# Filler matmuls on the tensor engine to hold its clock across two idle stretches: before the first attention scores and before the expert blocks

A Trainium2 kernel in raw Bass, reviewed for correctness before it was run.

## The reference

~~~python
import numpy as np
import jax
import jax.numpy as jnp
def _softmax(x, axis=-1):
    return jax.nn.softmax(x, axis=axis)
def _gelu(x):
    return jax.nn.gelu(x, approximate=True)
def _silu(x):
    return jax.nn.silu(x)
def _sigmoid(x):
    return jax.nn.sigmoid(x)
def _layernorm(x, axis=-1, eps=1e-05):
    m = jnp.mean(x, axis=axis, keepdims=True)
    v = jnp.var(x, axis=axis, keepdims=True)
    return (x - m) / jnp.sqrt(v + eps)
def _scatter_add(tgt, idx, src, axis=0):
    return tgt.at[idx].add(src)
def _segment_sum(src, seg, n):
    return jax.ops.segment_sum(src, seg, n)
kernel_name = 'mk_xattn_ffn_d2_seqx_r8_4cc5ed'
def setup_inputs(seed: int=0):
    np.random.seed(seed)
    _w = jnp.asarray
    def _rec_inputs():
        import jax
        import jax.numpy as jnp
        _rk = jax.random.key(seed)
        x = -0.0002928 + 1 * jax.random.normal(jax.random.fold_in(_rk, 1), (32, 128, 128), jnp.float32)
        _lenS = 128 - jax.random.randint(jax.random.fold_in(_rk, 7), (32,), 0, max(1, 128 // 4) + 1, jnp.int32)
        _lenS2 = 128 - jax.random.randint(jax.random.fold_in(_rk, 8), (32,), 0, max(1, 128 // 4) + 1, jnp.int32)
        _ctx_1024P = jax.random.normal(jax.random.fold_in(_rk, 11), (32, 16, 128), jnp.float32)
        _ctx_1024c = jax.random.dirichlet(jax.random.fold_in(_rk, 511), 0.3 * jnp.ones((16,), jnp.float32), (32, 128))
        _ctx_1024t = jnp.einsum('bsk,bkd->bsd', _ctx_1024c, _ctx_1024P)
        _ctx_1024t = _ctx_1024t * jax.lax.rsqrt(jnp.mean(jnp.square(_ctx_1024t)) + 1e-12) * 0.953939
        ctx_1024 = -1.39393e-06 + 0.999914 * (_ctx_1024t + 0.3 * jax.random.normal(jax.random.fold_in(_rk, 611), (32, 128, 128), jnp.float32))
        _validS = jnp.arange(128)[None, :] < _lenS[:, None]
        _validS2 = jnp.arange(128)[None, :] < _lenS2[:, None]
        _causal = jnp.tril(jnp.ones((128, 128), dtype=bool))
        mask_BxSxS2_ik1 = jnp.where(jnp.broadcast_to(_validS2[:, None, :], (32, 128, 128)), 1, 0).astype(jnp.int32)
        return (x, ctx_1024, mask_BxSxS2_ik1)
    x, ctx_1024, mask_BxSxS2_ik1 = _rec_inputs()
    def _L0_xattn_setup():
        import jax, jax.numpy as jnp
        import numpy as np
        import math
        D_MODEL = 128
        N_HEADS = 16
        D_K = D_MODEL // N_HEADS
        ROPE_BASE = 10000.0
        def rope_cos_sin(seq_len, d_k, base=ROPE_BASE, dtype=jnp.float32):
            inv_freq = 1.0 / base ** (jnp.arange(0, d_k, 2, dtype=dtype) / d_k)
            pos = jnp.arange(seq_len, dtype=dtype)
            freqs = jnp.outer(pos, inv_freq)
            return (jnp.cos(freqs), jnp.sin(freqs))
        def apply_rope(x, cos, sin):
            x1 = x[..., 0::2]
            x2 = x[..., 1::2]
            c = cos[None, None]
            s = sin[None, None]
            r1 = x1 * c - x2 * s
            r2 = x1 * s + x2 * c
            return jnp.stack([r1, r2], axis=-1).reshape(x.shape)
        key = jax.random.key(seed)
        ks = jax.random.split(key, 7)
        B, T = (2, 256)
        scale = 1.0 / math.sqrt(D_MODEL)
        return {'query': jax.random.normal(ks[0], (B, T, D_MODEL), jnp.float32), 'key': jax.random.normal(ks[1], (B, T, D_MODEL), jnp.float32), 'value': jax.random.normal(ks[2], (B, T, D_MODEL), jnp.float32), 'Wq': jax.random.normal(ks[3], (D_MODEL, D_MODEL), jnp.float32) * scale, 'Wk': jax.random.normal(ks[4], (D_MODEL, D_MODEL), jnp.float32) * scale, 'Wv': jax.random.normal(ks[5], (D_MODEL, D_MODEL), jnp.float32) * scale, 'Wo': jax.random.normal(ks[6], (D_MODEL, D_MODEL), jnp.float32) * scale}
    _L0_xattn_all = _L0_xattn_setup()
    _L0_xattn_in = {k: v for k, v in _L0_xattn_all.items() if k in ('Wq', 'Wk', 'Wv', 'Wo')}
    del _L0_xattn_all
    def _L0_ffn_setup():
        import jax, jax.numpy as jnp
        import numpy as np
        EPS = 1e-05
        def _quantize(W):
            gamma = jnp.mean(jnp.abs(W))
            return jnp.clip(jnp.round(W / (gamma + EPS)), -1.0, 1.0)
        key = jax.random.key(seed)
        k_x, k_w1, k_b1, k_w2, k_b2 = jax.random.split(key, 5)
        n_embd = 128
        d_ff = 4 * n_embd
        B, S = (4, 512)
        bound1 = 1.0 / np.sqrt(n_embd)
        bound2 = 1.0 / np.sqrt(d_ff)
        x = jax.random.normal(k_x, (B, S, n_embd), dtype=jnp.float32)
        W1 = jax.random.uniform(k_w1, (d_ff, n_embd), jnp.float32, -bound1, bound1)
        b1 = jax.random.uniform(k_b1, (d_ff,), jnp.float32, -bound1, bound1)
        W2 = jax.random.uniform(k_w2, (n_embd, d_ff), jnp.float32, -bound2, bound2)
        b2 = jax.random.uniform(k_b2, (n_embd,), jnp.float32, -bound2, bound2)
        return {'x': x, 'W1': W1, 'b1': b1, 'W2': W2, 'b2': b2}
    _L0_ffn_all = _L0_ffn_setup()
    _L0_ffn_in = {k: v for k, v in _L0_ffn_all.items() if k in ('W1', 'b1', 'W2', 'b2')}
    del _L0_ffn_all
    def _L1_xattn_setup():
        import jax, jax.numpy as jnp
        import numpy as np
        E = 128
        HQ = 16
        HK = 4
        D = E // HQ
        G = HQ // HK
        KVE = D * HK
        B = 2
        N = 256
        LN_EPS = 1e-05
        def _xavier(k, fan_out, fan_in):
            std = np.sqrt(2.0 / (fan_in + fan_out)).astype(np.float32)
            return jax.random.normal(k, (fan_out, fan_in), jnp.float32) * std
        key = jax.random.key(seed)
        ks = jax.random.split(key, 8)
        return {'query': jax.random.normal(ks[0], (B, N, E), jnp.float32), 'key': jax.random.normal(ks[1], (B, N, E), jnp.float32), 'value': jax.random.normal(ks[2], (B, N, E), jnp.float32), 'adj': jax.random.randint(ks[3], (B, N, N), 0, 2, jnp.int32), 'Wq': _xavier(ks[4], E, E), 'bq': jnp.zeros((E,), jnp.float32), 'Wk': _xavier(ks[5], KVE, E), 'bk': jnp.zeros((KVE,), jnp.float32), 'Wv': _xavier(ks[6], KVE, E), 'bv': jnp.zeros((KVE,), jnp.float32), 'Wo': _xavier(ks[7], E, E), 'bo': jnp.zeros((E,), jnp.float32), 'ln_g': jnp.ones((E,), jnp.float32), 'ln_b': jnp.zeros((E,), jnp.float32)}
    _L1_xattn_all = _L1_xattn_setup()
    _L1_xattn_in = {k: v for k, v in _L1_xattn_all.items() if k in ('Wq', 'bq', 'Wk', 'bk', 'Wv', 'bv', 'Wo', 'bo', 'ln_g', 'ln_b')}
    del _L1_xattn_all
    def _L1_ffn_setup():
        import jax, jax.numpy as jnp
        import numpy as np
        NUM_EXPERTS = 8
        IN_FEATURES = 128
        HIDDEN_FEATURES = 512
        GATE_DIM = 16
        EPS = 0.0001
        key = jax.random.key(seed)
        ks = jax.random.split(key, 7)
        hidden_states = jax.random.normal(ks[0], (1, 256, IN_FEATURES), dtype=jnp.float32)
        wg_red = jax.random.normal(ks[1], (GATE_DIM, IN_FEATURES), dtype=jnp.float32) * 0.02
        wg = jax.random.normal(ks[2], (NUM_EXPERTS, GATE_DIM), dtype=jnp.float32)
        w1 = jax.random.uniform(ks[3], (NUM_EXPERTS, IN_FEATURES, HIDDEN_FEATURES), dtype=jnp.float32)
        b1 = jax.random.uniform(ks[4], (NUM_EXPERTS, HIDDEN_FEATURES), dtype=jnp.float32)
        w2 = jax.random.uniform(ks[5], (NUM_EXPERTS, HIDDEN_FEATURES, IN_FEATURES), dtype=jnp.float32)
        b2 = jax.random.uniform(ks[6], (NUM_EXPERTS, IN_FEATURES), dtype=jnp.float32)
        return {'hidden_states': hidden_states, 'wg_red': wg_red, 'wg': wg, 'w1': w1, 'b1': b1, 'w2': w2, 'b2': b2}
    _L1_ffn_all = _L1_ffn_setup()
    _L1_ffn_in = {k: v for k, v in _L1_ffn_all.items() if k in ('wg_red', 'wg', 'w1', 'b1', 'w2', 'b2')}
    del _L1_ffn_all
    return {'x': x, 'ctx_1024': ctx_1024, 'mask_BxSxS2_ik1': mask_BxSxS2_ik1, 'L0_xattn_Wq': _L0_xattn_in['Wq'], 'L0_xattn_Wk': _L0_xattn_in['Wk'], 'L0_xattn_Wv': _L0_xattn_in['Wv'], 'L0_xattn_Wo': _L0_xattn_in['Wo'], 'L0_ffn_W1': _L0_ffn_in['W1'], 'L0_ffn_b1': _L0_ffn_in['b1'], 'L0_ffn_W2': _L0_ffn_in['W2'], 'L0_ffn_b2': _L0_ffn_in['b2'], 'L1_xattn_Wq': _L1_xattn_in['Wq'], 'L1_xattn_bq': _L1_xattn_in['bq'], 'L1_xattn_Wk': _L1_xattn_in['Wk'], 'L1_xattn_bk': _L1_xattn_in['bk'], 'L1_xattn_Wv': _L1_xattn_in['Wv'], 'L1_xattn_bv': _L1_xattn_in['bv'], 'L1_xattn_Wo': _L1_xattn_in['Wo'], 'L1_xattn_bo': _L1_xattn_in['bo'], 'L1_xattn_ln_g': _L1_xattn_in['ln_g'], 'L1_xattn_ln_b': _L1_xattn_in['ln_b'], 'L1_ffn_wg_red': _L1_ffn_in['wg_red'], 'L1_ffn_wg': _L1_ffn_in['wg'], 'L1_ffn_w1': _L1_ffn_in['w1'], 'L1_ffn_b1': _L1_ffn_in['b1'], 'L1_ffn_w2': _L1_ffn_in['w2'], 'L1_ffn_b2': _L1_ffn_in['b2']}
def reference(x, ctx_1024, mask_BxSxS2_ik1, L0_xattn_Wq, L0_xattn_Wk, L0_xattn_Wv, L0_xattn_Wo, L0_ffn_W1, L0_ffn_b1, L0_ffn_W2, L0_ffn_b2, L1_xattn_Wq, L1_xattn_bq, L1_xattn_Wk, L1_xattn_bk, L1_xattn_Wv, L1_xattn_bv, L1_xattn_Wo, L1_xattn_bo, L1_xattn_ln_g, L1_xattn_ln_b, L1_ffn_wg_red, L1_ffn_wg, L1_ffn_w1, L1_ffn_b1, L1_ffn_w2, L1_ffn_b2):
    import jax
    import jax.numpy as jnp
    def _L0_xattn_ref(query, key, value, Wq, Wk, Wv, Wo):
        import jax, jax.numpy as jnp
        import numpy as np
        import math
        D_MODEL = 128
        N_HEADS = 16
        D_K = D_MODEL // N_HEADS
        ROPE_BASE = 10000.0
        def rope_cos_sin(seq_len, d_k, base=ROPE_BASE, dtype=jnp.float32):
            inv_freq = 1.0 / base ** (jnp.arange(0, d_k, 2, dtype=dtype) / d_k)
            pos = jnp.arange(seq_len, dtype=dtype)
            freqs = jnp.outer(pos, inv_freq)
            return (jnp.cos(freqs), jnp.sin(freqs))
        def apply_rope(x, cos, sin):
            x1 = x[..., 0::2]
            x2 = x[..., 1::2]
            c = cos[None, None]
            s = sin[None, None]
            r1 = x1 * c - x2 * s
            r2 = x1 * s + x2 * c
            return jnp.stack([r1, r2], axis=-1).reshape(x.shape)
        B, Tq, _ = query.shape
        Tk = key.shape[1]
        Q = (query @ Wq.T).reshape(B, Tq, N_HEADS, D_K).transpose(0, 2, 1, 3)
        K = (key @ Wk.T).reshape(B, Tk, N_HEADS, D_K).transpose(0, 2, 1, 3)
        V = (value @ Wv.T).reshape(B, Tk, N_HEADS, D_K).transpose(0, 2, 1, 3)
        cos_q, sin_q = rope_cos_sin(Tq, D_K)
        cos_k, sin_k = rope_cos_sin(Tk, D_K)
        Q = apply_rope(Q, cos_q, sin_q)
        K = apply_rope(K, cos_k, sin_k)
        scores = jnp.einsum('bhqd,bhkd->bhqk', Q, K) / math.sqrt(D_K)
        attn = jax.nn.softmax(scores, axis=-1)
        out = jnp.einsum('bhqk,bhkd->bhqd', attn, V)
        out = out.transpose(0, 2, 1, 3).reshape(B, Tq, D_MODEL)
        return out @ Wo.T
    def _L0_ffn_ref(x, W1, b1, W2, b2):
        import jax, jax.numpy as jnp
        import numpy as np
        EPS = 1e-05
        def _quantize(W):
            gamma = jnp.mean(jnp.abs(W))
            return jnp.clip(jnp.round(W / (gamma + EPS)), -1.0, 1.0)
        Wq1 = _quantize(W1)
        Wq2 = _quantize(W2)
        h = jax.nn.relu(jnp.einsum('bsd,fd->bsf', x, Wq1) + b1)
        out = jnp.einsum('bsf,df->bsd', h, Wq2) + b2
        return out
    def _L1_xattn_ref(query, key, value, adj, Wq, bq, Wk, bk, Wv, bv, Wo, bo, ln_g, ln_b):
        import jax, jax.numpy as jnp
        import numpy as np
        E = 128
        HQ = 16
        HK = 4
        D = E // HQ
        G = HQ // HK
        KVE = D * HK
        B = 2
        N = 256
        LN_EPS = 1e-05
        def _xavier(k, fan_out, fan_in):
            std = np.sqrt(2.0 / (fan_in + fan_out)).astype(np.float32)
            return jax.random.normal(k, (fan_out, fan_in), jnp.float32) * std
        b, n, _ = query.shape
        q = query @ Wq.T + bq
        k = key @ Wk.T + bk
        v = value @ Wv.T + bv
        q = q.reshape(b, n, HQ, D).transpose(0, 2, 1, 3) / np.float32(np.sqrt(D))
        q = q.reshape(b, HK, G, n, D).transpose(0, 2, 1, 3, 4)
        k = k.reshape(b, n, HK, D).transpose(0, 2, 1, 3)
        v = v.reshape(b, n, HK, D).transpose(0, 2, 1, 3)
        sim = jnp.einsum('bghnd,bhsd->bghns', q, k)
        causal = jnp.tril(jnp.ones((n, n), bool))
        mask = causal[None, None, None, :, :] & (adj != 0)[:, None, None, :, :]
        neg = jnp.finfo(sim.dtype).min
        sim = jnp.where(mask, sim, neg)
        attn = jax.nn.softmax(sim, axis=-1)
        out = jnp.einsum('bghns,bhsd->bghnd', attn, v)
        out = out.transpose(0, 3, 2, 1, 4).reshape(b, n, E)
        mu = out.mean(-1, keepdims=True)
        var = jnp.mean(jnp.square(out - mu), -1, keepdims=True)
        out = (out - mu) / jnp.sqrt(var + LN_EPS) * ln_g + ln_b
        return out @ Wo.T + bo
    def _L1_ffn_ref(hidden_states, wg_red, wg, w1, b1, w2, b2):
        import jax, jax.numpy as jnp
        import numpy as np
        NUM_EXPERTS = 8
        IN_FEATURES = 128
        HIDDEN_FEATURES = 512
        GATE_DIM = 16
        EPS = 0.0001
        b, t, c = hidden_states.shape
        x = hidden_states.reshape(-1, c)
        xr = x @ wg_red.T
        wg_unit = wg / jnp.maximum(jnp.linalg.norm(wg, axis=1, keepdims=True), EPS)
        logits = xr @ wg_unit.T
        gates = jax.nn.softmax(logits, axis=1)
        indices_s = jnp.argmax(gates, axis=1)
        scores = jnp.max(gates, axis=1)
        E = wg.shape[0]
        out = jnp.zeros_like(x)
        for e in range(E):
            mask = (indices_s == e).astype(x.dtype)[:, None]
            h = jax.nn.gelu(x @ w1[e] + b1[e], approximate=False)
            out = out + mask * (h @ w2[e] + b2[e])
        out = out * scores[:, None]
        return out.reshape(b, t, c)
    x = x + _L0_xattn_ref(_layernorm(x, axis=-1), ctx_1024, ctx_1024, L0_xattn_Wq, L0_xattn_Wk, L0_xattn_Wv, L0_xattn_Wo)
    x = x + _L0_ffn_ref(_layernorm(x, axis=-1), L0_ffn_W1, L0_ffn_b1, L0_ffn_W2, L0_ffn_b2)
    x = x + _L1_xattn_ref(_layernorm(x, axis=-1), ctx_1024, ctx_1024, mask_BxSxS2_ik1, L1_xattn_Wq, L1_xattn_bq, L1_xattn_Wk, L1_xattn_bk, L1_xattn_Wv, L1_xattn_bv, L1_xattn_Wo, L1_xattn_bo, L1_xattn_ln_g, L1_xattn_ln_b)
    x = x + _L1_ffn_ref(_layernorm(x, axis=-1), L1_ffn_wg_red, L1_ffn_wg, L1_ffn_w1, L1_ffn_b1, L1_ffn_w2, L1_ffn_b2)
    return x
_drawn_inputs = setup_inputs
def setup_inputs(seed=0):
    import zlib
    import numpy as np
    out = dict(_drawn_inputs(seed))
    spreads = {'L1_xattn_bq': (0.0, 0.8),
     'L1_xattn_bk': (0.0, 0.8),
     'L1_xattn_bv': (0.0, 0.8),
     'L1_xattn_bo': (0.0, 0.8),
     'L1_xattn_ln_g': (1.0, 0.6),
     'L1_xattn_ln_b': (0.0, 0.8)}
    factors = {'L0_ffn_b1': 7.748,
     'L0_ffn_b2': 8.0,
     'L1_xattn_Wq': 8.0,
     'L1_xattn_Wk': 8.0,
     'L1_xattn_Wv': 5.888,
     'L1_xattn_Wo': 5.828,
     'L1_ffn_b1': 8.0,
     'L1_ffn_w2': 2.752,
     'L1_ffn_b2': 8.0}
    for name, (base, spread) in spreads.items():
        noise = np.random.default_rng([zlib.crc32(name.encode()), seed]).standard_normal(out[name].shape)
        drawn = base * np.exp(spread * noise) if base else spread * noise
        out[name] = jnp.asarray(drawn.astype(out[name].dtype))
    for name, factor in factors.items():
        out[name] = (out[name] * factor).astype(out[name].dtype)
    return out
~~~

## The kernel before

This version passed the check below.

Parts that the change does not touch are left out, as marked.

~~~python
from contextlib import ExitStack
from functools import partial
import numpy as np
import concourse.bass as bass
from concourse import mybir
ALU = mybir.AluOpType
ACT = mybir.ActivationFunctionType
AX = mybir.AxisListType
F32 = mybir.dt.float32
BF16 = mybir.dt.bfloat16
F16 = mybir.dt.float16
I32 = mybir.dt.int32
B, S, D = 32, 128, 128
HEADS, DK = 16, 8
KV1 = 4
FF = 512
FC = FF // 128
EXPERTS, GATE = 8, 16
QUARTERS = 4
HQ = HEADS // QUARTERS
PAIR = 2 * S
PAIRS = B // 2
BODY = 6
AHEAD = 8
START = -4
EARLY = 8
NB = (B - AHEAD) // BODY
QSLOT = (0, 0, 1, 0, 1, 2)
KSLOT = (0, 1, 0, 2, 1, 0)
SLOTS = len(QSLOT)
STRIDE = 8
MAXROW = SLOTS
TILE = 64
VW = DK + 1
VCOL = 32
HALF = VCOL // 2
GROUPS = ((0, 2), (2, 8), (8, 16), (16, 24), (24, 32))
SCALE = float(1.0 / np.sqrt(np.float32(DK)))
MASKED = -float(2.0 ** 100)
LN_EPS = 1e-5
RW = 2 * D + 4
SCORE_AT, TOKEN_AT = 2 * D, 2 * D + 1
TOKENS = B * S
BLOCKS = B + EXPERTS - 1
DUMMIES = BLOCKS - B
REGION = TOKENS + 128
TURNS = 3
LAST = B + 6
BIG_ROUND = 12582912.0
def build(nc, a, out):
    ctx = ExitStack()
    with ctx:
        def sb(name, shape, dt=F32):
            return ctx.enter_context(nc.sbuf_tensor(name, shape, dt))
        sems = {}
        def sem(name):
            if name not in sems:
                sems[name] = ctx.enter_context(nc.semaphore(name))
# ... lines 59 to 61 left out
        SCORE = ctx.enter_context(nc.psum_tensor("score", [128, 2, 512], F32))
        SCORET = ctx.enter_context(nc.psum_tensor("scoreT", [128, 2, 512], F32))
        bank = [SCORE[:, 0, :], SCORE[:, 1, :], SCORET[:, 0, :], SCORET[:, 1, :]]
        bank += [ctx.enter_context(nc.psum_tensor(f"bank{i}", [128, 512], F32)) for i in range(4, 8)]
        PVOUT = bank[4]
        MAXT = bank[7][:, 264:328].bitcast(BF16)
        XNT, VAL = bank[5][:, 0:PAIR], bank[5][:, PAIR:2 * PAIR]
        HEADED = bank[5][:, 0:HEADS * HALF]
        QK = bank[6]
        OUTT, OUTP, OUTX = bank[7][:, 0:128], bank[7][:, 136:264], bank[7][:, 128:264]
        SUMS, FOLD = bank[7][:, 328:330], bank[7][:, 376:512]
        RANKS = bank[4][:, 256:256 + 2 * EXPERTS]
        BASE = bank[6][:, PAIR:PAIR + 2 * EXPERTS]
        XR = sb("XR", [128, B, RW])
        X = XR[:, :, D:2 * D]
        LX = XR[:, :, D - EXPERTS:2 * D]
        LOGITS = XR[:, :, D - EXPERTS:D]
# ... lines 79 to 104 left out
        WGR = sb("WGR", [GATE, 128])
# ... lines 106 to 152 left out
        XA = [sb(f"XA{i}", [128, D])[:] for i in range(TURNS)]
        XB = [sb(f"XB{i}", [128, RW - D])[:] for i in range(TURNS)]
# ... lines 155 to 190 left out
        rows_d = nc.dram_tensor("expert_rows", [(EXPERTS + 1) * REGION, RW], F32, kind="Internal").ap()
# ... lines 192 to 214 left out
        X_CHUNKS = 4
        FIRST_LOADED, LOADED, EXPERTS_LOADED = 16 * len(first_loads), 16 * len(other_loads), 16 * len(expert_loads)
# ... lines 217 to 225 left out
        def run_early(step, p):
            if isinstance(p, int) and p >= PAIRS - EARLY:
                run(step, p - (PAIRS - EARLY) - AHEAD)
        def body_loop(eng, step, first=-AHEAD, before=None, end=B + 3):
            for t in range(first, BODY):
                if before and t in before:
# ... lines 232 to 267 left out
        def block_loop(eng, step, first, end):
            body["entered"] = False
            for j in range(first, 2 * TURNS):
                step(j, j % TURNS, j // TURNS + 1)
            body["entered"] = True
            with eng.Fori(1, BLOCKS // TURNS // 2) as i:
                for r in range(2 * TURNS):
                    step(i * (2 * TURNS) + r, r % TURNS, i * 2 + (r // TURNS + 1))
            body["entered"] = True
            for j in range(BLOCKS - TURNS, end):
                step(j, j % TURNS, j // TURNS + 1)
        block = ctx.enter_context(nc.Block())
        @block.sync
        def _(sp):
# ... lines 282 to 287 left out
            def attention(L):
# ... lines 289 to 307 left out
                def blank_max(k):
                    p, b = pair(k), turn(k)
                    if is_pair(p):
                        stack_free(p)
                        sp.dma_start(rows_of(Qs[b], MAXROW), nothing).then_inc(sem(f"stacked{L}{b}"), 16)
                def stack_both(k):
                    p, b = pair(k), turn(k)
                    if is_pair(p):
                        cut_q, cut_k = known(3 * (p + P0) + 3), known(3 * (p + P0) + 3)
                        sp.wait_ge(sem("q_pieces"), cut_q)
                        sp.wait_ge(sem("k_pieces"), cut_k)
                        for s in range(SLOTS):
                            sp.dma_start(rows_of(stack[b], s), both_pieces(b, s)).then_inc(sem(f"stacked{L}{b}"), 16)
                def max_rows(t, k):
                    if is_batch(t):
# ... lines 323 to 335 left out
            step = attention(0)
            for t in range(-AHEAD, START):
                run(step, t)
                if t == -AHEAD + 1:
# ... lines 340 to 344 left out
            sp.wait_ge(sem("zeros_set"), 1)
            body_loop(sp, step, START)
            for dst, src in expert_loads:
                sp.dma_start(dst, src).then_inc(sem("experts_loaded"), 16)
            sp.wait_ge(sem("zeros_set"), 1)
            sp.dma_start(rows_d[0:DUMMIES * 128, 0:2 * D].rearrange("(n p) w -> p n w", p=128),
                         zero.unsqueeze(1).broadcast_to([128, DUMMIES, 2 * D])).then_inc(sem("rows_blank"), 16)
            sp.dma_start(rows_d[0:DUMMIES * 128, 2 * D:RW], a["tails"][0:DUMMIES * 128]).then_inc(sem("rows_blank"), 16)
            sp.dma_start(blank[:, :, 2 * D:RW], a["tails"][DUMMIES * 128:].rearrange("(e p) w -> p e w", p=128)
                         ).then_inc(sem("tails_loaded"), 16)
            body_loop(sp, attention(1))
            sp.wait_ge(sem("tails_loaded"), 16)
            sp.wait_ge(sem("ends_ready"), 1)
# ... lines 358 to 370 left out
            sp.wait_ge(sem("rows_blank"), 16 * (2 + EXPERTS))
            sp.wait_ge(sem("scattered"), 16 * B)
            assert BLOCKS // TURNS % 2 == 1 and BLOCKS % TURNS == 0
            rows = {}
# ... lines 375 to 385 left out
        def _(pe):
            pe.wait_ge(sem("first_loaded"), FIRST_LOADED)
            def quantize_sums():
                pe.wait_ge(sem("abs_summed"), 2)
                nc.tensor.matmul(SUMS, ones[:], qred[:], start=True, stop=True).then_inc(sem("abs_total"), 1)
            def attention(L):
                T0, P0 = L * B, L * PAIRS
                n_kv = (HEADS, KV1)[L]
                m = n_kv * DK
                NORM = (2, 4)[L]
                WQ, WK, WV, WO = ((W0[:, 0, :], W0[:, 2, :], W0[:, 4, :], W0[:, 5, :]) if L == 0 else
# ... lines 397 to 406 left out
                def project_q(k, half):
                    p = pair(k)
                    if is_pair(p) and half <= 1 - L:
# ... lines 410 to 415 left out
                        mm = nc.tensor.matmul(QK[:, half * PAIR:(half + 1) * PAIR], W0[:, 1, :] if half else WQ, xnT[:],
                                              start=True, stop=True)
                        if half == 1 - L:
                            mm.then_inc(sem("q_projected"), 1)
                def base_logits(k):
                    p = pair(k)
                    if is_pair(p):
# ... lines 423 to 426 left out
                        for i in range(2):
                            nc.tensor.matmul(BASE[:, i * EXPERTS:(i + 1) * EXPERTS], xnT[:, i * S:(i + 1) * S], Wc[:],
                                             start=True, stop=True)
                def project_k(k, half):
                    p, b = pair(k), turn(k)
                    if is_pair(p) and half <= 1 - L:
# ... lines 433 to 439 left out
                        mm = nc.tensor.matmul(QK[:, half * PAIR:(half + 1) * PAIR], W0[:, 3, :] if half else WK, ctxT[b][:],
                                              start=True, stop=True)
                        if half == 1 - L:
                            mm.then_inc(sem("k_projected"), 1)
                def project_v(k, t):
                    p, b = pair(k), turn(k)
                    if is_pair(p):
# ... lines 447 to 450 left out
                        for h in range(2):
                            o = VAL[:, h * 128:h * 128 + m]
                            mm = nc.tensor.matmul(o, ctxT[b][:, h * S:(h + 1) * S], WV, start=True, stop=True)
                        mm.then_inc(sem("v_projected"), 1)
                def masks(out, of_stationary, of_moving):
                    for r in range(2):
                        nc.tensor.matmul(out[:, r, :].rearrange("p (h n) -> p h n", h=HQ), of_stationary,
                                         of_moving.unsqueeze(1).broadcast_to([128, HQ, 128]),
                                         start=True, stop=False, skip_group_check=True)
                def scores(t, half, k):
                    if not is_batch(t):
                        return
                    pb, tb = turn(k), k % 2
                    if half == 0:
                        pe.wait_ge(sem(f"stacked{L}{pb}"), 16 * (SLOTS + 1) * turns(k))
                        if L:
                            pe.wait_ge(sem("mask_made"), pair(k) + 1)
                    pe.wait_ge(sem("maxima"), count(2 * (t + T0) + half))
                    if L:
                        masks(SCORE, negI[:], mask[:, k % BODY, :])
                    for i in range(HQ):
                        h = half * HQ + i
                        kv = h if L == 0 else half
                        for r in range(2):
                            rows = slice(r * TILE, (r + 1) * TILE)
                            mm = nc.tensor.matmul(SCORE[:, r, i * 128:(i + 1) * 128], Qs[pb][rows, h, tb * S:(tb + 1) * S],
                                                  Ks[pb][rows, kv, tb * S:(tb + 1) * S],
                                                  start=(L == 0), stop=True, skip_group_check=bool(L))
                    mm.then_inc(sem("scores_ready"), 1)
                def scoresT(t, half, k):
# ... lines 481 to 486 left out
                    if L:
                        masks(SCORET, mask[:, k % BODY, :], negI[:])
                        for r in range(2):
                            rows = slice(r * TILE, (r + 1) * TILE)
                            mm = nc.tensor.matmul(SCORET[:, r, :].rearrange("p (h q) -> p h q", h=HQ),
                                                  Ks[pb][rows, half, tb * S:(tb + 1) * S],
                                                  Qs[pb][rows, half * HQ:(half + 1) * HQ, tb * S:(tb + 1) * S],
                                                  start=False, stop=True, skip_group_check=True)
                    else:
                        for i in range(HQ):
                            h = half * HQ + i
                            for r in range(2):
                                rows = slice(r * TILE, (r + 1) * TILE)
                                mm = nc.tensor.matmul(SCORET[:, r, i * 128:(i + 1) * 128], Ks[pb][rows, h, tb * S:(tb + 1) * S],
                                                      Qs[pb][rows, h, tb * S:(tb + 1) * S], start=True, stop=True)
                    mm.then_inc(sem("scoresT_ready"), 1)
                def pairs_before(p):
# ... lines 504 to 507 left out
                def pv(t, half, k):
# ... lines 509 to 516 left out
                    for r in range(2):
                        c = half * 2 + r
                        for i in range(HQ):
                            at = (packed_head(c, i) if L == 0 else c) * VCOL - r * HALF
                            mm = nc.tensor.matmul(PVOUT[VCOL * i:VCOL * (i + 1), half * 128:(half + 1) * 128],
# ... lines 522 to 535 left out
                def max_transpose(t):
                    if not isinstance(t, int) or t - 3 <= B:
                        pe.wait_ge(sem("attn_added"), count((t + T0) - 3))
                    if is_batch(t):
# ... lines 540 to 543 left out
                        nc.tensor.transpose(MAXT, negp[:].rearrange("p r d h -> p (r d h)"),
                                            eyeb[:]).then_inc(sem("negmax_transposed"), 1)
                def out_transpose(t):
                    if is_batch(t):
# ... lines 548 to 550 left out
                def out_project(t):
                    if is_batch(t):
                        if is_batch(t + 3):
                            pe.wait_ge(sem("negmaxT_ready"), t + T0 + 4)
                        pe.wait_ge(sem("outT_ready"), t + T0 + 1)
                        mm = nc.tensor.matmul(OUTX if L else OUTP, oT[:], WO, start=True, stop=True)
                        mm.then_inc(sem("out_projected"), 1)
                def ranks(k):
                    u, b = pair(k), turn(k)
                    if is_pair(u):
                        pe.wait_ge(sem("chosen_ready"), u + 1)
                        pe.wait_ge(sem("ranks_read"), count(u))
                        nc.tensor.matmul(RANKS, before[:], chosen[:, b, :, :].rearrange("p t e -> p (t e)"),
                                         start=True, stop=False, skip_group_check=True)
                        nc.tensor.matmul(RANKS[:, EXPERTS:], onesh[:], chosen[:, b, 0, :],
                                         start=False, stop=False, skip_group_check=True)
                        nc.tensor.matmul(RANKS.rearrange("p (t e) -> p t e", e=EXPERTS), onesh[:],
                                         sums[:, b:b + 1, :].broadcast_to([128, 2, EXPERTS]),
                                         start=False, stop=True, skip_group_check=True).then_inc(sem("ranked"), 1)
                def project(j, half):
                    if j % 2 == 0:
# ... lines 572 to 596 left out
            def ffn(early):
                def transposes(p, b):
                    if is_pair(p):
                        pe.wait_ge(sem("f_xn_ready"), 2 * p + 2)
                        pe.wait_ge(sem("f_xnT_ready"), count(p - 1))
                        for h in range(2):
                            mm = nc.tensor.transpose(bank[b][:, h * S:(h + 1) * S], fxn[:, b, h, :], eye[:])
                        mm.then_inc(sem("f_transposed"), 1)
                def up(p, b):
                    if is_pair(p):
                        pe.wait_ge(sem("f_xnT_ready"), p + 1)
                        for c in range(FC):
                            if c % 2 == 0:
                                pe.wait_ge(sem("f_relu"), count(FC * (p - 1) + c + 2))
                            mm = nc.tensor.matmul(bank[2 + c // 2][:, c % 2 * PAIR:(c % 2 + 1) * PAIR], F1[:, c * 128:(c + 1) * 128],
                                                  fxnT[:, b, :], start=True, stop=True)
                            if c % 2 == 1:
                                mm.then_inc(sem("f_up"), 1)
                def down(p, b):
                    pe.wait_ge(sem("f_relu"), FC * (p + 1))
                    for h in range(2):
                        pe.wait_ge(sem("f_added"), count(2 * p + h - 1))
                        for c in range(FC):
                            mm = nc.tensor.matmul(bank[(4, 7)[h]][:, 0:128], hT[:, b, c, h * S:(h + 1) * S], F2[:, c, :],
                                                  start=(c == 0), stop=(c == FC - 1))
                        mm.then_inc(sem("f_down"), 1)
                def step(p, b):
                    transposes(p + 2, b)
                    up(p + 1, 1 - b)
                    down(p, b)
                    run_early(early, p)
                def first_transposes():
                    pe.wait_ge(sem("maxima"), 2 * B)
                    transposes(0, 0)
                    transposes(1, 1)
                def first_up():
                    pe.wait_ge(sem("exp_done"), 2 * B)
                    pe.wait_ge(sem("quantized"), 2)
                    up(0, 0)
                def rest():
                    pe.wait_ge(sem("ln_folded"), 3)
                    pe.wait_ge(sem("attn_added"), B)
                    pair_loop(pe, step)
                    pe.wait_ge(sem("f_added"), 2 * PAIRS)
                return first_transposes, first_up, rest
            def counts():
                pe.wait_ge(sem("summed"), 2 * PAIRS)
                nc.tensor.matmul(bank[6][:, 0:EXPERTS], onesh[:], sums[:, PAIRS % TURNS, :], start=True, stop=True
                                 ).then_inc(sem("counted"), 1)
            def experts():
                def step(j, r, turn):
                    n1, n2 = (r + 1) % TURNS, (r + 2) % TURNS
                    if not isinstance(j, int) or j + 2 < BLOCKS:
                        pe.wait_ge(sem(f"xa_loaded{n2}"), 16 * (turn + (r + 2) // TURNS))
                        pe.wait_ge(sem("b_xT_ready"), count(j + 2))
                        nc.tensor.transpose(bank[0][:, 0:128], XA[n2], eye[:]).then_inc(sem("b_transposed"), 1)
                    if not isinstance(j, int) or 0 <= j + 1 < BLOCKS:
                        if isinstance(j, int) and j + 2 >= BLOCKS:
                            pe.wait_ge(sem("b_xT_ready"), j + 2)
                        pe.wait_ge(sem("b_picked"), count(j + 2))
                        for c in range(FC):
                            mm = nc.tensor.matmul(bank[1 + n1][:, c * 128:(c + 1) * 128], W1e[n1][:, c * 128:(c + 1) * 128], bxT[n1],
                                                  start=True, stop=True)
                        mm.then_inc(sem("b_up"), 1)
                    if not isinstance(j, int) or 0 <= j < BLOCKS:
                        e = pe.value_load(expert[0:1, bass.ds(j, 1)], min_val=0, max_val=EXPERTS - 1)
                        pe.wait_ge(sem("b_y_ready"), count(j + 1 - TURNS))
                        nc.tensor.matmul(bank[4 + r][:, 0:D], thrice[:], bpieces[:, bass.ds(e, 1), :].rearrange("p o n -> p (o n)"),
                                         start=True, stop=False)
                        pe.wait_ge(sem("b_gelu"), count(j + 1))
                        for c in range(FC):
                            mm = nc.tensor.matmul(bank[4 + r][:, 0:D], bhT[r][:, c * 128:(c + 1) * 128],
                                                  M2[:, bass.ds(e, 1), c:c + 1, :].rearrange("p o c n -> p (o c n)"),
                                                  start=False, stop=(c == FC - 1))
                        mm.then_inc(sem("b_down"), 1)
                pe.wait_ge(sem("biases_cut"), 1)
                block_loop(pe, step, -2, BLOCKS)
            step = attention(0)
            for t in range(-AHEAD, START):
                run(step, t)
            pe.wait_ge(sem("weights_loaded"), LOADED)
            def gate_turn():
                pe.wait_ge(sem("gate_unit"), 5)
                nc.tensor.transpose(FOLD[0:GATE, 0:EXPERTS], wgs[:, 1, :], eye[0:EXPERTS, 0:EXPERTS]).then_inc(sem("gate_T"), 1)
            def gate_through():
                pe.wait_ge(sem("gate_unitT"), 1)
                nc.tensor.matmul(FOLD[:, 0:EXPERTS], WGR[:], wgT[:], start=True, stop=True).then_inc(sem("gate_joined"), 1)
            def gate_sums():
                pe.wait_ge(sem("gate_plain"), 1)
                nc.tensor.matmul(FOLD[:, 0:EXPERTS], ones[:], Wcp[:], start=True, stop=True).then_inc(sem("gate_total"), 1)
            def gate_of_output():
                pe.wait_ge(sem("gate_centred"), 1)
                nc.tensor.matmul(FOLD[:, 0:EXPERTS], W1OT[:], Wc[:], start=True, stop=True).then_inc(sem("gate_output"), 1)
            def bias_through():
                pe.wait_ge(sem("ln_scaled"), 4)
                nc.tensor.matmul(FOLD, lnb[:], W1X[:], start=True, stop=False, skip_group_check=True)
                nc.tensor.matmul(FOLD[:, 0:EXPERTS], bob[:], Wc[:], start=False, stop=True, skip_group_check=True
                                 ).then_inc(sem("ln_summed"), 1)
            def column_sums():
                nc.tensor.matmul(FOLD, ones[:], W1G[:], start=True, stop=True).then_inc(sem("ln_summed"), 1)
            def sums_and_transposes():
                column_sums()
                first_transposes()
            early = attention(1)
            first_transposes, first_up, rest = ffn(early)
            body_loop(pe, step, START, {B - 7: quantize_sums, B - 5: gate_turn, B - 4: gate_through, B - 3: gate_sums,
                                        B - 2: gate_of_output, B - 1: bias_through, B: sums_and_transposes, B + 1: first_up})
            rest()
            body_loop(pe, early, EARLY - AHEAD, {B + 4: counts}, LAST)
            experts()
        @block.scalar
        def _(act):
            act.wait_ge(sem("ones_set"), 1)
            nc.scalar.activation(warm[:], ones[:, 0:1], ACT.Exp).then_inc(sem("warm"), 1)
            def attention(L):
                T0, P0 = L * B, L * PAIRS
                def evac_xnT(k):
                    p = pair(k)
                    if is_pair(p):
                        act.wait_ge(sem("xn_transposed"), p + P0 + 1)
                        act.wait_ge(sem("q_projected"), count(p + P0))
                        nc.scalar.copy(xnT[:], XNT).then_inc(sem("xnT_ready"), 1)
                def whole(k, which):
                    p = pair(k)
                    if is_pair(p):
                        nm = "qk"[which]
                        act.wait_ge(sem(f"{nm}_projected"), p + P0 + 1)
                        act.wait_ge(sem(f"{nm}_pieces"), count(3 * (p + P0)))
                        nc.scalar.activation(full[which][:], QK[:, 0:PAIR], ACT.Identity, bias=cols[:, which:which + 1]
                                             ).then_inc(sem(f"{nm}_full"), 1)
                def high(k, which):
                    p = pair(k)
                    if is_pair(p):
                        nm = "qk"[which]
                        act.wait_ge(sem(f"{nm}_full"), p + P0 + 1)
                        act.wait_ge(sem(f"stacked{L}{turn(k)}"), count(16 * (SLOTS + 1) * (turns(k) - 1)))
                        nc.scalar.copy(pieces[turn(k)][:, 3 * which, :], full[which][:]).then_inc(sem(f"{nm}_high"), 1)
                def values(k):
                    p = pair(k)
                    if is_pair(p):
                        n_kv = (HEADS, KV1)[L]
                        src = VAL.rearrange("p (b n) -> p b n", b=2)[:, :, 0:n_kv * DK]
                        j = k % BODY
                        act.wait_ge(sem("v_projected"), p + P0 + 1)
                        act.wait_ge(sem("pv_done"), count(4 * (p + P0) - 8))
                        nc.scalar.copy(Vc[:, j:j + 2, 0:n_kv * VCOL].rearrange("p b (h e) -> p b h e", e=VCOL)[:, :, :, 0:DK],
                                       src.rearrange("p b (h d) -> p b h d", d=DK)).then_inc(sem("v_ready"), 1)
                def exps(t, half):
                    if is_batch(t):
                        act.wait_ge(sem("scoresT_ready"), 2 * (t + T0) + half + 1)
                        act.wait_ge(sem("pv_done"), count(2 * (t + T0) + half - 1))
                        nc.scalar.activation(P32[:, half * 2:half * 2 + 2, :], SCORET[:], ACT.Exp, scale=SCALE).then_inc(sem("exp_done"), 1)
                def evac_outs(t):
                    if is_batch(t):
                        act.wait_ge(sem("pv_done"), 2 * (t + T0) + 2)
# ... lines 752 to 819 left out
            def ffn(early):
                def evac_xnT(p, b):
                    if is_pair(p):
                        act.wait_ge(sem("f_transposed"), p + 1)
                        act.wait_ge(sem("f_up"), count(2 * (p - 1)))
                        nc.scalar.copy(fxnT[:, b, :], bank[b][:, 0:PAIR]).then_inc(sem("f_xnT_ready"), 1)
                def relus(p, b):
                    if is_pair(p):
                        for c in range(FC):
                            act.wait_ge(sem("f_up"), 2 * p + c // 2 + 1)
                            act.wait_ge(sem("f_down"), count(2 * (p - 1)))
                            nc.scalar.activation(hT[:, b, c, :], bank[2 + c // 2][:, c % 2 * PAIR:(c % 2 + 1) * PAIR], ACT.Relu,
                                                 bias=F1b[:, c:c + 1]).then_inc(sem("f_relu"), 1)
                def step(p, b):
# ... lines 834 to 843 left out
            def experts():
                def step(j, r, turn):
                    n1, n2 = (r + 1) % TURNS, (r + 2) % TURNS
                    if not isinstance(j, int) or j + 2 < BLOCKS:
                        act.wait_ge(sem("b_transposed"), count(j + 3))
                        nc.scalar.copy(bxT[n2], bank[0][:, 0:128]).then_inc(sem("b_xT_ready"), 1)
                    if not isinstance(j, int) or 0 <= j + 1 < BLOCKS:
                        act.wait_ge(sem("b_up"), count(j + 2))
                        for c in range(FC):
                            ins = nc.scalar.activation(bhT[n1][:, c * 128:(c + 1) * 128], bank[1 + n1][:, c * 128:(c + 1) * 128],
                                                       ACT.Gelu, bias=b1e[n1][:, c:c + 1])
                        ins.then_inc(sem("b_gelu"), 1)
                nc.scalar.activation(warm[:], ones[:, 0:1], ACT.Gelu).then_inc(sem("warm"), 1)
                block_loop(act, step, -2, BLOCKS)
            step = attention(0)
            for t in range(-AHEAD, START):
                run(step, t)
                if t == -AHEAD + 2:
# ... lines 862 to 865 left out
            first_evacs, rest = ffn(early)
            body_loop(act, step, START, {B + 1: first_evacs})
            rest()
            body_loop(act, early, EARLY - AHEAD, None, LAST)
            act.wait_ge(sem("tails_loaded"), 16)
            act.wait_ge(sem("ends_ready"), 1)
# ... lines 872 to 876 left out
        def _(pool):
# ... lines 878 to 892 left out
            def x_shift(name, tiles, n, index):
                nc.gpsimd.tensor_tensor(xsd[:, tiles], xmv[:, tiles, 1], powers[:, 5:6].broadcast_to([128, n]), ALU.add
                                        ).then_inc(sem(name + "_rstd"), 1)
                pool.wait_ge(sem(name + "_rstd"), 3 * index + 1)
                nc.gpsimd.tensor_tensor(xrs[:, tiles], xsd[:, tiles], powers[:, 0:1].broadcast_to([128, n]), ALU.pow
                                        ).then_inc(sem(name + "_rstd"), 1)
                pool.wait_ge(sem(name + "_rstd"), 3 * index + 2)
# ... lines 900 to 909 left out
            def attention(L):
# ... lines 911 to 948 left out
                def add_bias(k):
                    p = pair(k)
                    if is_pair(p):
                        pool.wait_ge(sem("xn_ready"), 2 * (p + P0) + 2)
                        pool.wait_ge(sem("base_read"), p + 1)
                        x = LX[:, 2 * p:2 * p + 2, :]
                        nc.gpsimd.tensor_tensor(x, x, bias1[:].unsqueeze(1).broadcast_to([128, 2, EXPERTS + 128]), ALU.add
                                                ).then_inc(sem("x_biased"), 1)
                def mean_rstd(u):
# ... lines 958 to 966 left out
                def scatter(t):
                    if is_batch(t):
# ... lines 969 to 971 left out
                        nc.gpsimd.indirect_dma_start(out=rows_d, out_offset=bass.IndirectOffsetOnAxis(ap=sloti[:, t:t + 1], axis=0),
                                                     in_=XR[:, t, :], in_offset=None).then_inc(sem("scattered"), 16)
                def step(t, j):
                    split_max(t + 1, j + 1)
# ... lines 976 to 994 left out
            for i in range(2):
                nc.gpsimd.memset(Qs[i], 0.0).then_inc(sem("stacks_cleared"), 1)
            for t in range(-AHEAD, START):
                run(step, t)
            early = attention(1)
# ... lines 1000 to 1002 left out
            def ffn_bias(p):
                if is_pair(p):
                    pool.wait_ge(sem("f_xn_ready"), 2 * p + 2)
                    x = X[:, 2 * p:2 * p + 2, :] if isinstance(p, int) else X[:, bass.ds(p * 2, 2), :]
                    nc.gpsimd.tensor_tensor(x, x, rowsb[:, 2:3, :].broadcast_to([128, 2, 128]), ALU.add).then_inc(sem("f_biased"), 1)
            def ffn_step(p, b):
                ffn_rstd(p + 4, b)
# ... lines 1010 to 1015 left out
            def gate_norm():
                pool.wait_ge(sem("gate_unit"), 2)
                nc.gpsimd.tensor_tensor(wgn[:, 1:2], wgn[:, 0:1], powers[0:EXPERTS, 4:5], ALU.pow).then_inc(sem("gate_norm"), 1)
            body_loop(pool, step, START, {-3: partial(x_group, 2), -2: partial(x_group, 3), -1: partial(x_group, 4),
                                          B - 7: gate_norm,
                                          B - 1: partial(ffn_rstd, 0, 0), B: partial(ffn_rstd, 1, 1),
# ... lines 1022 to 1045 left out
        def _(dve):
# ... lines 1047 to 1069 left out
            def attention(L):
                T0, P0 = L * B, L * PAIRS
                n_kv = (HEADS, KV1)[L]
                NORM = (2, 4)[L]
# ... lines 1074 to 1077 left out
                def rotate(k, which):
# ... lines 1079 to 1084 left out
                    for tab, dst, off in ((cosT, rotA, 0), (sinT, rotB, PAIR)):
                        ins = nc.vector.tensor_tensor(
                            dst[which][:].rearrange("p (b s) -> p b s", b=2),
                            QK[:, off:off + PAIR].rearrange("p (b s) -> p b s", b=2),
                            tab[:].unsqueeze(1).broadcast_to([128, 2, 128]), ALU.mult)
                        ins.then_inc(sem(f"{nm}_rotated"), 1)
                def values(k):
# ... lines 1092 to 1110 left out
                def maxima(t, half, k):
                    if is_batch(t):
                        dve.wait_ge(sem("scores_ready"), 2 * (t + T0) + half + 1)
                        dve.wait_ge(sem("negmax_split"), count(4 * (t + T0) - 4))
                        nc.vector.tensor_reduce(negmax[:, k % 2, :, half * HQ:(half + 1) * HQ],
                                                SCORE[:].rearrange("p r (h k) -> p r h k", h=HQ),
                                                AX.X, ALU.max, negate=True).then_inc(sem("maxima"), 1)
                headed = HEADED.rearrange("p (h e) -> p h e", e=HALF)
                def denominators(t):
# ... lines 1120 to 1122 left out
                def norm_out(t):
                    if is_batch(t):
                        dve.wait_ge(sem("out_transposed"), count(t + T0))
                        dve.wait_ge(sem(f"out_norm{L}"), NORM * t + 1)
                        nc.vector.tensor_tensor(onorm[:].rearrange("p (h d) -> p h d", d=DK), headed[:, :, 0:DK],
                                                rden[:].unsqueeze(2).broadcast_to([128, HEADS, DK]), ALU.mult).then_inc(sem(f"out_norm{L}"), 1)
                def out_stats(t, k):
                    if is_batch(t):
# ... lines 1131 to 1149 left out
                def base_values(k):
                    p = pair(k)
                    if is_pair(p):
# ... lines 1153 to 1156 left out
                        nc.vector.tensor_tensor(LOGITS[:, tiles, :], BASE.rearrange("p (t e) -> p t e", e=EXPERTS),
                                                xsd[:, tiles].unsqueeze(2).broadcast_to([128, 2, EXPERTS]), ALU.mult).then_inc(sem("base_read"), 1)
                def tile_stats(t):
                    if is_batch(t):
# ... lines 1161 to 1164 left out
                def choose(u):
# ... lines 1166 to 1168 left out
                    dve.wait_ge(sem("attn_added"), 2 * u + 2 + T0)
                    nc.vector.tensor_reduce(top[:, 0, tiles], LOGITS[:, tiles, :], AX.X, ALU.max, negate=True).then_inc(sem("topped"), 1)
                    dve.wait_ge(sem("m_stats"), 2 * u + 2)
                    nc.vector.bn_aggr(mmv[:, 2 * u, :], mstats[:, 2 * u, :]).then_inc(sem("m_aggregated"), 1)
# ... lines 1173 to 1241 left out
            def ffn(early):
# ... lines 1243 to 1253 left out
                def add(p):
                    dve.wait_ge(sem("f_biased"), p + 1)
                    for h in range(2):
                        dve.wait_ge(sem("f_down"), 2 * p + h + 1)
                        x = x_of(p)(h)
                        nc.vector.tensor_tensor(x, x, bank[(4, 7)[h]][:, 0:128], ALU.add).then_inc(sem("f_added"), 1)
                def x_stats(p):
                    dve.wait_ge(sem("f_added"), 2 * p + 2)
# ... lines 1262 to 1282 left out
            def end_rows():
                dve.wait_ge(sem("counted"), 1)
                nc.vector.tensor_scalar(ends[:], bank[6][0:1, 0:EXPERTS], 0.0, None, ALU.add).then_inc(sem("ends_ready"), 1)
            def table():
                c = bank[6][:, 0:EXPERTS]
# ... lines 1288 to 1297 left out
                nc.vector.tensor_tensor(past[:, 0], blk[:].unsqueeze(2).broadcast_to(over),
                                        first[0:1, 0, 1:EXPERTS + 1].unsqueeze(1).broadcast_to(over), ALU.is_ge).then_inc(sem("placing"), 1)
                nc.vector.scalar_tensor_tensor(first[0:1, 2, 0:EXPERTS], rank[0:1, :], float(REGION), zero[0:1, 0:EXPERTS],
                                               ALU.mult, ALU.add).then_inc(sem("placing"), 1)
# ... lines 1302 to 1308 left out
                dve.wait_ge(sem("placing"), 10)
                nc.vector.tensor_tensor(past[:, 1], past[:, 0], steps[:].unsqueeze(1).broadcast_to(over), ALU.mult).then_inc(sem("placing"), 1)
                dve.wait_ge(sem("placing"), 11)
                nc.vector.tensor_reduce(place[:, 1, :], past[:, 1], AX.X, ALU.add).then_inc(sem("placing"), 1)
# ... lines 1313 to 1378 left out
            FW = (F1[:], F2[:].rearrange("p c n -> p (c n)"))
            def sum_weights():
                dve.wait_ge(sem("weights_loaded"), LOADED)
                for i, w in enumerate(FW):
                    nc.vector.tensor_reduce(qred[:, i:i + 1], w, AX.X, ALU.add, apply_absolute_value=True).then_inc(sem("abs_summed"), 1)
            def mean_abs():
                dve.wait_ge(sem("abs_total"), 1)
# ... lines 1386 to 1474 left out
def kernel(**inputs):
# ... lines 1476 to 1518 left out
    for name, v in arrays.items():
        v = np.ascontiguousarray(v)
        feeds[f"in_{name}"] = v
        aps[name] = nc.dram_tensor(f"in_{name}", v.shape, mybir.dt.from_np(v.dtype), kind="ExternalInput").ap()
    out = nc.dram_tensor("out_0", (TOKENS + (DUMMIES + EXPERTS) * 128, D), F32, kind="ExternalOutput").ap()
# ... lines 1524 to 1527 left out
~~~

## The change

The tensor engine's clock drops when the array idles. The change fills two waits with throwaway bf16 identity matmuls: the wait for the first pair's stacked Q/K pieces, and the wait for the last rows to be scattered to the experts. After an opening burst in each wait, each burst is paced by the progress of the DMAs being waited for, so the array stays busy up to the first useful matmul. The products go to PSUM banks that hold no live data at those moments.

~~~diff
--- before.py
+++ after.py
@@ -642,8 +642,23 @@
             def counts():
                 pe.wait_ge(sem("summed"), 2 * PAIRS)
                 nc.tensor.matmul(bank[6][:, 0:EXPERTS], onesh[:], sums[:, PAIRS % TURNS, :], start=True, stop=True
                                  ).then_inc(sem("counted"), 1)
+            def keep_clock(target, n):
+                for _ in range(n):
+                    nc.tensor.matmul(target.rearrange("p (h n) -> p h n", h=HQ), eyeb[:],
+                                     eyeb[:].unsqueeze(1).broadcast_to([128, HQ, 128]), start=True, stop=True)
+            def until_first_scores():
+                pe.wait_ge(sem("k_pieces"), 3)
+                keep_clock(bank[1], 6)
+                for i in range(1, SLOTS + 1):
+                    pe.wait_ge(sem(f"stacked{0}{0}"), 16 * i)
+                    keep_clock(bank[1], 3)
+            def until_first_rows():
+                keep_clock(bank[7], 4)
+                for i in range(B - 4, B + 1):
+                    pe.wait_ge(sem("scattered"), 16 * i)
+                    keep_clock(bank[7], 12 if i == B else 4)
             def experts():
                 def step(j, r, turn):
                     n1, n2 = (r + 1) % TURNS, (r + 2) % TURNS
                     if not isinstance(j, int) or j + 2 < BLOCKS:
@@ -698,12 +713,13 @@
                 column_sums()
                 first_transposes()
             early = attention(1)
             first_transposes, first_up, rest = ffn(early)
-            body_loop(pe, step, START, {B - 7: quantize_sums, B - 5: gate_turn, B - 4: gate_through, B - 3: gate_sums,
+            body_loop(pe, step, START, {-2: until_first_scores, B - 7: quantize_sums, B - 5: gate_turn, B - 4: gate_through, B - 3: gate_sums,
                                         B - 2: gate_of_output, B - 1: bias_through, B: sums_and_transposes, B + 1: first_up})
             rest()
             body_loop(pe, early, EARLY - AHEAD, {B + 4: counts}, LAST)
+            until_first_rows()
             experts()
         @block.scalar
         def _(act):
             act.wait_ge(sem("ones_set"), 1)
~~~

## The check

The check is the build for the chip, then a run in the instruction-level simulator with its race detector on. The run must end, and the outputs must be finite and agree with the reference within bounds. The ways it can end:

A. it passes
B. a data race: two accesses to the same memory (SBUF, PSUM or DRAM) that nothing orders, a PSUM bank conflict among them
C. a semaphore race: a wait that different increments can meet, or an increment or clear that is not ordered with a wait and can change what the wait sees
D. deadlock or hang: instructions wait on each other for ever, whether the build finds the cycle, the simulator stops, or the run times out
E. NaN or inf turns up in an output or on the way
F. wrong values: finite, but they differ from the reference by more than the check allows
G. a read of memory that was never written or still holds another tile's data, or an access out of bounds
H. the build refuses the kernel: no space, an operand or instruction that the hardware rules do not allow, or a check of the builder such as low-precision accumulation
I. the chip stops the program with an error

## The review, before the run

**Filler target before the scores, `bank[1]`.** This is `SCORE[:, 1, :]`. Its readers in the code shown are `maxima`, which waits on `scores_ready`, and later the FFN and the experts. At step -2 no score has been made, so no reader is in flight. `scores(0, 0)` follows on the same engine, and with `start=(L == 0)` it overwrites all four 128-column groups of both halves. No filler value survives, and safe order needs only in-order matmuls.

**Filler target before the experts, `bank[7]`.** It holds `OUTT`, `OUTX`, `MAXT`, `SUMS` and `FOLD`.
- The last `OUTX` reader is closed by `pe.wait_ge(sem("attn_added"), count((t + T0) - 3))`. The guard `t - 3 <= B` lets that wait reach all 64 additions, assuming the hidden step calls `max_transpose(B + 3)`.
- `OUTT` is closed by the `outT_ready` wait in `out_project`, and `MAXT` by its `negmaxT_ready` wait.
- `FOLD` is closed by `ln_folded`, and the FFN's half by `f_added`.
- The experts use banks 0 to 6 only, so nothing reads the filler.

**Shapes and types.** The stationary operand is 128x128 bf16. The moving operand is `[128, 4, 128]`, so N = 512, which is one fp32 bank. `masks` already uses the same broadcast form.

`bank[1]` is an access pattern, but `bank[7]` is a bare PSUM tensor. `target.rearrange` is called on it directly, whereas the visible code always slices a tensor first. This is a smaller build risk.

**`eyeb`.** It is now read at step -2, probably earlier than `max_transpose` first reads it. If it is loaded, `first_loaded` or `weights_loaded` covers it. If an engine makes it, the order rests on `k_pieces`. The line is hidden.

**Deadlock.** `until_first_scores` asks for `k_pieces` 3 and `stacked00` up to 96. `scores(0, 0)` needs 112 on that semaphore anyway. The added wait hangs only if a projection of pair 0 still lies in step -2 ahead of the scores, and the eight-step lead makes that unlikely. `until_first_rows` ends at `16 * B`, the value SP already waits for. `ranks` and `counts` are behind PE by then, so the scatters need nothing more from it.

**Semaphore counts: the place that deserves the least trust.** `stacked00` receives seven DMAs per turn: one from `blank_max` and six from the `for s in range(SLOTS)` loop of `stack_both`. Each adds 16, and the six are issued back to back with no wait between them. The old consumer asks for `16 * (SLOTS + 1) * turns(k)`, which is 112 on the first turn. Only all seven together can reach that.

The new loop asks for 16, 32, 48, 64, 80 and 96. With seven unordered completions, any one of them, or partial engine counts from several, can meet 16. Six of the seven in any combination can meet 96.

The Trainium skill's page "DMA: Bandwidth & Descriptors" says completion is not FIFO per issuing engine. It also says that in-flight DMAs sharing a semaphore leave an intermediate value ambiguous.

The same pattern appears on `scattered`. The waits at 448, 464, 480 and 496 come from 32 indirect DMAs, several of which may be in flight. Only 512 is unambiguous.

No data depends on these intermediate waits, so the arithmetic would be right on the chip. A detector that demands one definite set of increments behind each wait would still reject them. The visible old waits on grouped DMA semaphores use full totals, among them `LOADED`, `16 * (2 + EXPERTS)` and `16 * B`. The first suspect is `pe.wait_ge(sem(f"stacked{0}{0}"), 16 * i)`. It is harmless only if the detector treats one queue's DMAs as completing in order.

**Numerics.** Identity products are finite and discarded. The later `start=True` clears the bank's written bits.

Chances: A 25%, B 6%, C 52%, D 4%, E 1%, F 1%, G 2%, H 8%, I 1%.

Forecast: C

## The result

The version failed with a semaphore race.

~~~text
SemaphoreRace: PE (I-1132) waits for semaphore $112 stacked00 >= 16, which can be met by SP (I-87) (incremented it to 16) and also by SP (I-90) (incremented it to 32): on hardware the wait may pass after either.
~~~

## The repair

A later version passed the same check. Against the failing version:

~~~diff
--- before.py
+++ after.py
@@ -643,27 +643,24 @@
                 pe.wait_ge(sem("summed"), 2 * PAIRS)
                 nc.tensor.matmul(bank[6][:, 0:EXPERTS], onesh[:], sums[:, PAIRS % TURNS, :], start=True, stop=True
                                  ).then_inc(sem("counted"), 1)
             def keep_clock(target, n):
                 for _ in range(n):
                     nc.tensor.matmul(target.rearrange("p (h n) -> p h n", h=HQ), eyeb[:],
                                      eyeb[:].unsqueeze(1).broadcast_to([128, HQ, 128]), start=True, stop=True)
             def until_first_scores():
                 pe.wait_ge(sem("k_pieces"), 3)
-                keep_clock(bank[1], 6)
-                for i in range(1, SLOTS + 1):
-                    pe.wait_ge(sem(f"stacked{0}{0}"), 16 * i)
-                    keep_clock(bank[1], 3)
+                keep_clock(bank[1], 14)
             def until_first_rows():
-                keep_clock(bank[7], 4)
-                for i in range(B - 4, B + 1):
-                    pe.wait_ge(sem("scattered"), 16 * i)
-                    keep_clock(bank[7], 12 if i == B else 4)
+                pe.wait_ge(sem("ends_ready"), 1)
+                keep_clock(bank[7], 8)
+                pe.wait_ge(sem("expert_ready"), 1)
+                keep_clock(bank[7], 20)
             def experts():
                 def step(j, r, turn):
                     n1, n2 = (r + 1) % TURNS, (r + 2) % TURNS
                     if not isinstance(j, int) or j + 2 < BLOCKS:
                         pe.wait_ge(sem(f"xa_loaded{n2}"), 16 * (turn + (r + 2) // TURNS))
                         pe.wait_ge(sem("b_xT_ready"), count(j + 2))
                         nc.tensor.transpose(bank[0][:, 0:128], XA[n2], eye[:]).then_inc(sem("b_transposed"), 1)
                     if not isinstance(j, int) or 0 <= j + 1 < BLOCKS:
                         if isinstance(j, int) and j + 2 >= BLOCKS:
~~~

## Why

**The fault.** `until_first_scores` counts single DMA completions on a semaphore that a whole group of DMAs shares:

`for i in range(1, SLOTS + 1):`
`pe.wait_ge(sem(f"stacked{0}{0}"), 16 * i)`

The name expands to `stacked00`, so layer 0, stack slot 0. `SLOTS` is 6, and the waits ask for 16, 32, 48, 64, 80 and 96.

On SP, one turn of that slot adds 16 seven times. `blank_max` issues one DMA, `rows_of(Qs[b], MAXROW), nothing`. `stack_both` then issues six in `for s in range(SLOTS):`. SP never waits on `stacked00` between them in these two functions. The waits on `q_pieces` and `k_pieces` concern the source pieces and say nothing about whether the blanking DMA has landed.

The old consumer, in `scores`, asks for `16 * (SLOTS + 1) * turns(k)`. That is 112 on the first turn, which only all seven DMAs together can reach. The value 16 can be reached by any one of the seven.

**The message.** PE's wait for 16 "can be met by SP (I-87) (incremented it to 16) and also by SP (I-90) (incremented it to 32)". In the simulated run I-87 finished first and I-90 second. Nothing orders the two completions, so I-90 alone could have taken the count to 16.

The two numbers differ by three. That fits `blank_max`'s DMA, the two SP waits that open `stack_both`, and then its first DMA. The hidden body of SP's step leaves this assignment unproved. The race is the same for any two of the seven.

**The repair.** Deleting the loop over `stacked00` removes the reported wait. What remains is `pe.wait_ge(sem("k_pieces"), 3)`, already there, followed by one burst of 14.

The second helper loses its waits on `scattered` for 448, 464, 480 and 496, the same form of partial count, and also the one for 512. It now waits for 1 on `ends_ready`, which `end_rows` on DVE raises by one, and for 1 on `expert_ready`, whose increment is not printed.

This is a cure: neither helper still waits for a partial count on a semaphore that several DMAs share. The price is that the filler is no longer paced by the progress of the transfers.

The new burst sizes have nothing to do with the race. Filler before the scores goes from 6 + 6 × 3 = 24 matmuls to 14. Filler before the experts goes from 4 + 4 × 4 + 12 = 32 to 28. `keep_clock` itself is unchanged.

A smaller change that also removes the reported wait would drop the two loops and keep the opening bursts (not run).

**Not settled.**
- The printed message names one race, so it does not show whether the later `stacked00` waits or the `scattered` waits would also be refused. The `scattered` case depends on whether Pool waits between scatters.
- The passing version clears `keep_clock`'s operands, its use of the bare tensor `bank[7]`, and the use of `bank[1]` behind `k_pieces`.
- It does not clear `bank[7]` as the failing version used it. There the first burst followed the body loop directly; in the repair it follows `ends_ready`.

## On a chip

The ambiguity is real on a chip, but by the printed code the harm would be limited to timing: a wait could pass early and let a filler burst run sooner than meant. The filler's results are not used, a burst to each bank already precedes the ambiguous waits, and `scores` still waits for the full 112. That DMAs sharing a semaphore can meet each other's thresholds rests on the Trainium skill's page "DMA: Bandwidth & Descriptors"; the limited harm rests on the code, and no chip run is shown.

## The review in hindsight

The forecast was right, and so was the place: the review named `pe.wait_ge(sem(f"stacked{0}{0}"), 16 * i)` as the first suspect.

The deciding step was to list every producer of `stacked00` in one turn, one from `blank_max` and six from `stack_both`, and set the total of 112 against the new thresholds of 16 to 96. It then asked which increments could reach 16 and 96. It also separated the two questions: no data depends on the waits, yet the detector may still refuse them.

Two small points. It stressed the six DMAs "issued back to back with no wait between them", while the reported pair, three numbers apart, fits `blank_max` and the first of the six better. Its words "any one of them" cover that case. It also called the waits on `scattered` "the same pattern"; the printed message does not mention them, so that part is unconfirmed.

## What to carry to other kernels

When a change adds a wait on an existing DMA semaphore, list every DMA that increments it and ask whether more than one set of completions can reach the new value. With several DMAs in flight on one semaphore, a count short of all of them does not say which have landed; such a partial count is no reliable progress meter, even when all are issued from one engine. The rule holds for waits that guard no data as well: the detector refused a wait that only paced filler work. When pacing such work, look for a semaphore whose threshold one definite set of increments can reach.
